# A change to a kernel

A Trainium2 kernel in raw Bass. Each change is traced through the code before it is run; then its result is given, and at the end why.

## The inputs

From the reference program:

~~~python
kernel_name = 'mk_lm_tower_d1_tok_ids1024_r4_e8c4a8'
~~~

The reference program's inputs, by name, type and shape:

~~~text
x: int32 [1, 2048]
L0_tok_weight: float32 [32000, 256]
L0_attn_w_cq: float32 [256, 96]
L0_attn_g_qnorm: float32 [96]
L0_attn_w_dq_nope: float32 [96, 512]
L0_attn_w_dq_rope: float32 [96, 1024]
L0_attn_w_ckv: float32 [256, 32]
L0_attn_g_kvnorm: float32 [32]
L0_attn_w_dk_nope: float32 [32, 512]
L0_attn_w_dv: float32 [32, 512]
L0_attn_w_krope: float32 [256, 64]
L0_attn_w_imp: float32 [256, 1]
L0_attn_w_selk: float32 [256, 1536]
L0_attn_w_selv: float32 [256, 512]
L0_attn_w_wink: float32 [256, 1536]
L0_attn_w_winv: float32 [256, 512]
L0_attn_w_gate: float32 [256, 3]
L0_attn_w_proj: float32 [512, 256]
L0_ffn_router_w: float32 [8, 256]
L0_ffn_w_gate: float32 [8, 512, 256]
L0_ffn_w_up: float32 [8, 512, 256]
L0_ffn_w_down: float32 [8, 256, 512]
~~~

## The kernel

This version passes the check below. Parts that the changes do not touch are left out, as marked.

~~~python
from contextlib import ExitStack
import concourse.bass as bass
from concourse import mybir
F32 = mybir.dt.float32
F32R = mybir.dt.float32r
BF16 = mybir.dt.bfloat16
I32 = mybir.dt.int32
ALU = mybir.AluOpType
ACT = mybir.ActivationFunctionType
AX = mybir.AxisListType
P = 128
T = 2048
C = 256
NT = T // P
KC = C // P
H = 16
NOPE, ROPE, HALF = 32, 64, 32
DQK = NOPE + ROPE
# ... lines 19 to 22 left out
SCALE = float(DQK) ** -0.5
MASKED = -1.0e30
CH = 512
NJ = T // CH
WINDOW, SELECT, LATENT = 0, 1, 2
NB = 3
GATE = {LATENT: 0, SELECT: 1, WINDOW: 2}
QA = DQK + NB
E, F = 8, 512
NG = H // 4
# ... lines 33 to 41 left out
        self.eng, self.sem, self.base, self.n, self.after = eng, sem, base, 0, after
# ... lines 43 to 59 left out
def embed(nc, g, a, x, weight):
# ... lines 61 to 65 left out
    with ExitStack() as ctx:
# ... lines 67 to 73 left out
        rows = tile("tok_rows", [P, NT, C])
# ... lines 75 to 107 left out
        def _(pool):
# ... lines 109 to 116 left out
            cst.add(nc.gpsimd.tensor_copy(g.ident16[:], g.ident[:]))
            cst.add(nc.gpsimd.memset(g.mask_qk[:], 0.0))
            cst.add(nc.gpsimd.memset(g.mask_kq[:], 0.0))
# ... lines 120 to 122 left out
            cst.add(nc.gpsimd.affine_select(out=g.mask_kq[:], in_=g.mask_kq[:], compare_op=ALU.is_ge, fill=MASKED,
                                            base=0, pattern=[[1, P]], channel_multiplier=-1))
            pool.wait_ge(s["idx"], 16)
            for t in range(NT):
                nc.gpsimd.indirect_dma_start(out=rows[:, t, :], out_offset=None, in_=weight,
# ... lines 128 to 139 left out
        def _(act):
# ... lines 141 to 147 left out
            nc.scalar.activation(h0[:].rearrange("p t c -> p (t c)"), rows[:].rearrange("p t c -> p (t c)"),
# ... lines 149 to 162 left out
        def _(dve):
# ... lines 164 to 178 left out
            v.add(nc.vector.tensor_scalar(below[:], rows[:], scale[:, 1:2], -0.5, ALU.mult, ALU.is_lt))
            v.wait()
            v.add(nc.vector.tensor_scalar(rows[:], rows[:], scale[:, 1:2], 0.5, ALU.mult, ALU.is_gt))
            v.wait()
            nc.vector.tensor_tensor(rows[:], rows[:], below[:], ALU.subtract).then_inc(s["tern"], 1)
            dve.wait_ge(s["tern"], 1)
            v.add(nc.vector.tensor_reduce(tsum[:], rows[:], axis=AX.X, op=ALU.add))
# ... lines 186 to 188 left out
            nc.vector.tensor_tensor(g.U[:], rows[:], tsum[:].unsqueeze(2).to_broadcast([P, NT, C]),
# ... lines 190 to 201 left out
def project(nc, g, a):
    with ExitStack() as ctx:
# ... lines 204 to 219 left out
        before = tile("before", [P, P], BF16)
        t1, t2, full = (tile("kr_" + n, [ROPE, CH]) for n in ("t1", "t2", "full"))
# ... lines 222 to 225 left out
        bank = [ctx.enter_context(nc.psum_tensor(f"b_ps{i}", [P, CH], F32)) for i in range(8)]
        s = {k: nc.alloc_semaphore("b_" + k) for k in
             ("w", "wd", "tab", "gain", "whi", "wlo", "tr", "ut", "sm", "smev", "smev1", "v", "std", "rt", "lat", "lt", "lhi", "llo",
              "kt", "kt1", "full", "khi", "klo", "vps", "vf", "vhi", "vlo", "vst0", "vst1", "kst0", "kst1", "nst0", "nst1", "nst2", "arst", "arld",
# ... lines 230 to 382 left out
        def _(act):
# ... lines 384 to 412 left out
            for j in range(NJ):
                act.wait_ge(s["full"], j + 1)
                if j >= 2:
                    act.wait_ge(s[f"kst{j % 2}"], 32)
                nc.scalar.copy(kr_hi[:, j % 2, :], full[:]).then_inc(s["khi"], 1)
# ... lines 418 to 431 left out
        def _(dve):
# ... lines 433 to 467 left out
            for j in range(NJ):
# ... lines 469 to 476 left out
                nc.vector.tensor_tensor(full[:], t1[:], t2[:], ALU.add).then_inc(s["full"], 1)
                dve.wait_ge(s["khi"], j + 1)
                dve.wait_ge(s["full"], j + 1)
                nc.vector.tensor_tensor(kr_lo[:, j % 2, :], full[:], kr_hi[:, j % 2, :].bitcast(F32), ALU.subtract).then_inc(s["klo"], 1)
# ... lines 481 to 498 left out
def select(nc, g, a):
    with ExitStack() as ctx:
# ... lines 501 to 510 left out
        wk = tile("wselk", [P, KC, H * DQK])
        wv = tile("wselv", [P, KC, H * DV])
        ktm = tile("ks_tok", [KEEP, H, DQK])
        krt = tile("ks_rot", [KEEP, H, DQK])
# ... lines 515 to 518 left out
        klo = tile("ks_lo_all", [DQK, H, P], F32R)
        gm = tile("gate_tmp", [P, 8])
        vs = tile("v_sel", [P, H, DV])
        bank = [ctx.enter_context(nc.psum_tensor(f"s_ps{i}", [P, CH], F32)) for i in range(8)]
        s = {k: ctx.enter_context(nc.semaphore("s_" + k)) for k in
             ("w", "t", "p", "v", "flag", "run", "pos", "hot", "sel", "selc", "ks", "rope", "kt", "khi", "klo", "vsc", "vone", "st", "ge", "gx", "c1")}
        block = ctx.enter_context(nc.Block())
        @block.sync
        def _(sp):
# ... lines 528 to 535 left out
            sp.dma_start(g.ks_dram[:, QA:QA + DQK, :].rearrange("h r k -> r h k"), klo[:].bitcast(F32)).then_inc(s["st"], 16)
            sp.wait_ge(s["st"], 32)
        @block.gpsimd
        def _(pool):
# ... lines 540 to 551 left out
            c1.add(nc.gpsimd.memset(g.onehot[DQK:QA, :], 0.0))
            c1.wait()
            c1.add(nc.gpsimd.affine_select(out=g.onehot[DQK:QA, :], in_=g.onehot[DQK:QA, :], compare_op=ALU.not_equal, fill=1.0,
                                           base=0, pattern=[[-1, NB]], channel_multiplier=1))
            c1.wait()
            c1.add(nc.gpsimd.tensor_copy(khi[DQK:QA, :, :].rearrange("r h k -> r (h k)"),
                                         g.onehot[DQK:QA, SELECT:SELECT + 1].to_broadcast([NB, H * P])))
# ... lines 559 to 561 left out
        def _(pe):
# ... lines 563 to 574 left out
            for n in range(4):
# ... lines 576 to 578 left out
                last.then_inc(s["ks"], 1)
            pe.wait_ge(s["rope"], 1)
            for h in range(H):
                last = nc.tensor.transpose(bank[h // 8][0:DQK, (h % 8) * KEEP:(h % 8 + 1) * KEEP], krt[:, h, :], g.ident[0:KEEP, 0:KEEP])
            last.then_inc(s["kt"], 1)
        @block.scalar
        def _(act):
            act.wait_ge(s["ge"], 1)
            nc.scalar.activation(gm[:, 2:5], g.gates[:], ACT.Exp, bias=gm[:, 0:1], accum_out=gm[:, 1:2]).then_inc(s["gx"], 1)
            act.wait_ge(s["ks"], 4)
# ... lines 589 to 595 left out
            for n in range(2):
                for r in range(0, P, KEEP):
                    nc.scalar.copy(khi[0:DQK, 8 * n:8 * n + 8, r:r + KEEP], bank[n][0:DQK, :].rearrange("p (h k) -> p h k", h=8)).then_inc(s["khi"], 1)
        @block.vector
        def _(dve):
# ... lines 601 to 628 left out
            dve.wait_ge(s["ks"], 3)
# ... lines 630 to 633 left out
            x1, x2 = ktm[:, :, NOPE:NOPE + HALF], ktm[:, :, NOPE + HALF:DQK]
# ... lines 635 to 640 left out
            v.add(nc.vector.tensor_copy(krt[:, :, 0:NOPE], ktm[:, :, 0:NOPE]))
            v.wait()
            v.add(nc.vector.tensor_tensor(krt[:, :, NOPE:NOPE + HALF], kt1[:], kt2[:], ALU.subtract))
            nc.vector.tensor_tensor(krt[:, :, NOPE + HALF:DQK], kt3[:], kt4[:], ALU.add).then_inc(s["rope"], 1)
            for n in range(2):
                dve.wait_ge(s["khi"], 2 * n + 2)
                for r in range(0, P, KEEP):
                    nc.vector.tensor_tensor(klo[:, 8 * n:8 * n + 8, r:r + KEEP], bank[n][0:DQK, :].rearrange("p (h k) -> p h k", h=8),
                                            khi[0:DQK, 8 * n:8 * n + 8, r:r + KEEP].bitcast(F32), ALU.subtract).then_inc(s["klo"], 1)
            dve.wait_ge(s["vone"], 2)
            v.add(nc.vector.tensor_tensor(g.v_one[:, :, 2 * DV:3 * DV], vs[:], g.v_one[:, :, DV:2 * DV].bitcast(F32), ALU.subtract))
            v.wait()
def row(b, j):
    out = []
    for d in range(4):
        out += [(b, j, k) for k in range(d * j, d * j + j)] + [(b, j, 4 * j + d)]
    return out
def units():
    w = [row(WINDOW, j) for j in range(NJ)]
    w[1].insert(3, (SELECT, 0, 0))
    w[2].insert(6, (SELECT, 1, 0))
    w[3].insert(11, (SELECT, 3, 0))
    w[3].insert(5, (SELECT, 2, 0))
    return [u for r in w for u in r] + [u for j in range(NJ) for u in row(LATENT, j)]
UNITS = units()
NU = len(UNITS)
HU = UNITS.index((LATENT, 0, 0))
ORDER = (WINDOW, LATENT, SELECT)
LAST_UNIT = {b: max(i for i, u in enumerate(UNITS) if u[0] == b) for b in ORDER}
def outputs():
    first, last = {}, {}
    for i, (b, j, k) in enumerate(UNITS):
        first.setdefault((b, j), i)
        last[b, j] = i
    done = {o: n for n, o in enumerate(sorted(last, key=last.get))}
    late = sorted(last, key=last.get)[-2:]
    owner = {0: (late[0], -1), 1: (late[1], -1)}
    ends = lambda x: last[x[0]] + NU * x[1]
    bank, before = {}, {}
    for o in sorted(first, key=first.get):
        n = min(owner, key=lambda k: ends(owner[k]))
        assert ends(owner[n]) < first[o]
        bank[o], before[o] = n, owner[n]
        owner[n] = (o, 0)
    assert [owner[n][0] for n in (0, 1)] == late
    return done, {i: o for o, i in last.items()}, bank, before
DONE, ENDS, BANK, BEFORE = outputs()
PARTS = ("nope", "x1", "x2")
def max_tasks(h, b, js):
    if b == SELECT:
        return [("max", h, b, q, 0) for q in range(2)]
    return [("max", h, b, q, c) for j in js for q in range(4 * j, 4 * j + 4) for c in range(q // 4 + 1)]
def prep_tasks(g, j):
    return [("prep", g, what, j, part) for what in ("q", "kw") for part in range(3)]
def schedule():
    first = [t for j in range(NJ) for t in prep_tasks(0, j)] + max_tasks(0, SELECT, None) + max_tasks(0, WINDOW, range(NJ)) + [("neg", 0, 1)]
    at = {}
    def spread(h, tasks, lo, hi):
        for n, t in enumerate(tasks):
            at.setdefault((h, lo + n * (hi - lo) // len(tasks)), []).append(t)
    for h in range(H):
        if h + 4 < H:
            spread(h, prep_tasks(h // 4 + 1, h % 4), 1, 19)
        spread(h, max_tasks(h, LATENT, range(NJ)), 9, HU - 5)
        spread(h, [("neg", h, 0)], HU - 5, HU - 4)
        if h + 1 < H:
            spread(h, max_tasks(h + 1, SELECT, None) + max_tasks(h + 1, WINDOW, range(NJ)), HU - 4, NU - 7)
            spread(h, [("neg", h + 1, 1)], NU - 7, NU - 6)
    return first, at
FIRST, AT = schedule()
ALL_X = FIRST + [t for h in range(H) for i in range(NU) for t in AT.get((h, i), ())]
XN = {t: n for n, t in enumerate(ALL_X)}
NX = 3
PREP = [t for t in ALL_X if t[0] == "prep"]
OUTS = {t: n for n, t in enumerate(("out", g, what, j, r) for g in range(NG) for j in range(NJ) for what in ("q", "kw") for r in range(3))}
NO = 3
LAST_MAX = {(t[1], t[2]): XN[t] for t in ALL_X if t[0] == "max"}
XP = {t: n for n, t in enumerate(PREP)}
# ... lines 719 to 724 stand in the diff
SLOTS, LSLOTS = 6, 4
NPROB = 3
def attend(nc, g, a):
    with ExitStack() as ctx:
        tile = lambda n, s, d=F32: ctx.enter_context(nc.sbuf_tensor(n, s, d))
        q_hi = [tile(f"q_hi{i}", [QA, T], F32R) for i in range(2)]
        q_lo = [tile(f"q_lo{i}", [DQK, T], F32R) for i in range(2)]
        kw_hi = [tile(f"kw_hi{i}", [QA, T], F32R) for i in range(2)]
        kw_lo = tile("kw_lo", [DQK, T], F32R)
        k1_hi, k1_lo = tile("k1_hi", [QA, T], F32R), tile("k1_lo", [DQK, T], F32R)
        ks_hi = [tile(f"ks_hi{i}", [QA, P], F32R) for i in range(2)]
        ks_lo = [tile(f"ks_lo{i}", [DQK, P], F32R) for i in range(2)]
        vals = {b: tile(n, [P, NT, P], F32R) for b, n in ((WINDOW, "v_win"), (LATENT, "v_lat"))}
        p_hi, p_lo = tile("p_hi", [P, SLOTS, CH], F32R), tile("p_lo", [P, LSLOTS, CH], F32R)
        prob = tile("prob", [P, NPROB, CH])
        raw_o = tile("raw_o", [P, 2, 3, CH])
        low_sum = tile("low_sum", [P, 2, 2, CH])
        weight = tile("o_weight", [P, 3, CH])
        sums, gates = tile("row_sums", [P, 3, NT]), tile("row_gates", [P, 3, NT])
        mpart = tile("max_part", [P, NT, NJ])
        nm = tile("neg_max", [P, 2 * NT])
        nm_t = tile("neg_max_t", [2 * NT, P], F32R)
        in_u, in_l = tile("in_u", [P, KC, CH], F32R), tile("in_lat", [QL, 2, CH], F32R)
        in_t = tile("in_tab", [P, 5, CH])
        wq, wkw = tile("in_wq", [QL, 2, 3 * P], F32R), tile("in_wkw", [P, 2, KC, 3 * P], F32R)
        turned = tile("turned", [P, 4, CH])
        full = tile("full", [P, NO, CH])
        st_hi, st_lo = tile("st_hi", [P, NO, CH], F32R), tile("st_lo", [P, NO, CH], F32R)
        ps_s = [ctx.enter_context(nc.psum_tensor(f"ps_s{i}", [P, CH], F32)) for i in range(3)]
# ... lines 754 to 760 stand in the diff
        k_hi = {LATENT: [k1_hi] * 2, WINDOW: kw_hi, SELECT: ks_hi}
        k_lo = {LATENT: [k1_lo] * 2, WINDOW: [kw_lo] * 2, SELECT: ks_lo}
        def unit(h, i):
            return NU * h + i + 1
        def back(h, i, lag):
            n = NU * h + i - lag
            return divmod(n, NU) if n >= 0 else None
        def width(i):
            b, j, k = UNITS[i]
            return (max(0, k - 4 * j) * P if b != SELECT else 0), (KEEP if b == SELECT else 0)
        def lower_count(h, i):
            own = LO_DVE if i in LO_DVE else LO_POOL
            return "lo_dve" if own is LO_DVE else "lo_pool", len(own) * h + own.index(i) + 1
        def lower_done(eng, h, i):
            if i < 0:
                h, i = h - 1, i + NU
            if h >= 0:
                name, n = lower_count(h, i)
                eng.wait_ge(s[name], n)
        def wait_unit(eng, name, h, i):
            if unit(h, i) > 0:
                eng.wait_ge(s[name], unit(h, i))
        def output_of(i):
            return ENDS.get(i)
        def read_count(b, j, h):
            return 12 * h + DONE[b, j] + 1
        def low_slot(b):
            return 0 if b == WINDOW else 1
        def low_stored(eng, b, h):
            if b == LATENT or h:
                prev = (SELECT, h) if b == LATENT else (WINDOW if b == WINDOW else LATENT, h - 1)
                low_count(eng, *prev)
                eng.wait_ge(s["o_read"], read_count(prev[0], NJ - 1, prev[1]))
        def low_count(eng, b, h):
            if b == WINDOW:
                eng.wait_ge(s["low0"], 32 * (h + 1))
            else:
                eng.wait_ge(s["low1"], 32 * (2 * h + (1 if b == SELECT else 2)))
        def row_start(part):
            return (0, NOPE, NOPE + HALF)[part]
        def out_number(t, part):
            return OUTS[("out", t[1], t[2], t[3], part)]
        def low_done(eng, n):
            m, k = divmod(n, 6)
            eng.wait_ge(s["low_pool" if k else "low_dve"], 5 * m + k if k else m + 1)
        def full_free(eng, n):
            n -= NO if n % 6 != 3 else 2 * NO
            if n >= 0:
                low_done(eng, n)
        @block.sync
        def _(sp):
            def load_ks(h):
                if h >= 2:
                    wait_unit(sp, "scores", h - 2, LAST_UNIT[SELECT])
                sp.dma_start(ks_hi[h % 2][:].bitcast(F32), g.ks_dram[h, 0:QA, :]).then_inc(s["ks"], 16)
                sp.dma_start(ks_lo[h % 2][:].bitcast(F32), g.ks_dram[h, QA:QA + DQK, :]).then_inc(s["ks"], 16)
            def load_q(h):
                if h >= 2:
                    wait_unit(sp, "scores", h - 2, NU - 1)
                for n, half in enumerate((q_hi, q_lo)):
                    for part in range(3):
                        sp.dma_start(half[h % 2][row_start(part):row_start(part) + NOPE, :].bitcast(F32),
                                     g.q_dram[n, h // 4, part, h % 4 * NOPE:(h % 4 + 1) * NOPE, :]).then_inc(s["q"], 16)
            def load_kw(h, n):
                back_h = (2, 1)[n]
                if h >= back_h:
                    wait_unit(sp, "scores", h - back_h, LAST_UNIT[WINDOW])
                half = (kw_hi[h % 2], kw_lo)[n]
                for part in range(3):
                    sp.dma_start(half[row_start(part):row_start(part) + NOPE, :].bitcast(F32),
                                 g.kw_dram[n, h // 4, part, h % 4 * NOPE:(h % 4 + 1) * NOPE, :]).then_inc(s[("kw", "kw_low")[n]], 16)
            def load_k1(h):
                if h >= 1:
                    wait_unit(sp, "scores", h - 1, LAST_UNIT[LATENT])
                for n, half in enumerate((k1_hi, k1_lo)):
                    sp.dma_start(half[0:NOPE, :].bitcast(F32), g.kn_dram[n, h * NOPE:(h + 1) * NOPE, :]).then_inc(s["k1"], 16)
            def load_v(h, b):
                if h >= 1:
                    wait_unit(sp, "pv", h - 1, LAST_UNIT[b])
                sp.dma_start(vals[b][:, :, DV:3 * DV].bitcast(F32), g.v_dram[0 if b == LATENT else 1, h].rearrange("p (t n) -> p t n", n=2 * DV)
                             ).then_inc(s["v_l" if b == LATENT else "v_w"], 16)
            def load_q_inputs(n):
                j = n % NJ
                if n:
                    sp.wait_ge(s["x_read"], XN[PREP[6 * n - 4]] + 1)
# ... lines 846 to 848 left out
            def load_kw_inputs(n):
                j = n % NJ
                if n:
                    sp.wait_ge(s["x_read"], XN[PREP[6 * n - 1]] + 1)
# ... lines 853 to 860 left out
            def store_out(gr, j, what, part):
                n = OUTS[("out", gr, what, j, part)]
                sp.wait_ge(s["up"], n + 1)
# ... lines 864 to 871 left out
            def store_rows(h, n):
                sp.wait_ge(s["nmax_t"], NEG[("neg", h, n)] + 1)
                for r, b in enumerate((LATENT,) if n == 0 else (WINDOW, SELECT)):
                    sp.dma_start(q_hi[h % 2][DQK + b:DQK + b + 1, :].bitcast(F32).rearrange("o (t q) -> o t q", q=P),
# ... lines 876 to 904 left out
            for n, half in enumerate((k1_hi, k1_lo)):
                sp.dma_start(half[NOPE:DQK, :].bitcast(F32), g.kr_dram[n]).then_inc(s["k1r"], 16)
# ... lines 907 to 925 left out
            for h in range(H):
                gr, j = h // 4 + 1, h % 4
                prep = gr < NG
# ... lines 929 to 934 left out
                if prep:
# ... lines 936 to 945 left out
                if prep:
# ... lines 947 to 953 left out
                if prep:
# ... lines 955 to 975 left out
            store_sums(H - 1, 1)
            load_sums(H - 1)
            store_inverse(H - 1)
            load_weight(H - 1)
            store_output(H - 1)
            sp.wait_ge(s["store"], 16 * H)
        def turn_sum(pool, t):
            if t[0] == "prep" and t[4] == 2:
                n = out_number(t, 1)
                pool.wait_ge(s["turn"], XP[t] // 3 + 1)
                for r, (x, y, op) in enumerate(((0, 2, ALU.subtract), (1, 3, ALU.add))):
                    full_free(pool, n + r)
                    nc.gpsimd.tensor_tensor(full[:, (n + r) % NO, :], turned[:, x, :], turned[:, y, :], op).then_inc(s["back"], 1)
        def turn_low(pool, t):
            if t[0] == "prep" and not (t[2] == "q" and t[4] == 0) and t[4] != 1:
                for part in ((0,) if t[4] == 0 else (1, 2)):
                    n = out_number(t, part)
                    pool.wait_ge(s["up"], n + 1)
                    nc.gpsimd.tensor_tensor(st_lo[:, n % NO, :], full[:, n % NO, :], st_hi[:, n % NO, :].bitcast(F32), ALU.subtract).then_inc(s["low_pool"], 1)
        def lower(eng, h, i):
            c, low = width(i)
            wait_unit(eng, "p_up", h, i)
            wait_unit(eng, "pv", h, i - LSLOTS)
            on_dve = i in LO_DVE
            ns = nc.vector if on_dve else nc.gpsimd
            upper = p_hi[low:P, i % SLOTS, c:CH]
            ns.tensor_tensor(upper if low else p_lo[:, i % LSLOTS, c:CH], prob[low:P, i % NPROB, c:CH],
                             upper.bitcast(F32), ALU.subtract).then_inc(s["lo_dve" if on_dve else "lo_pool"], 1)
        @block.gpsimd
        def _(pool):
            nc.gpsimd.memset(mpart[:], -3.0e38).then_inc(s["set"], 1)
            for b in (WINDOW, LATENT):
                for c in (0, 3 * DV):
                    nc.gpsimd.memset(vals[b][:, :, c:c + DV].bitcast(F32), 1.0).then_inc(s["set"], 1)
            for n, t in enumerate(FIRST):
                turn_sum(pool, t)
                if n:
                    turn_low(pool, FIRST[n - 1])
            for h in range(H):
                for i in range(NU):
                    for t in AT.get((h, i - 1), ()):
                        turn_sum(pool, t)
                    if i in LO_POOL:
                        lower(pool, h, i)
                    for t in AT.get((h, i - 3), ()):
                        turn_low(pool, t)
        def round_up(act, t):
            if t[0] != "prep" or t[4] == 1:
                return
            for part in ((0,) if t[4] == 0 else (1, 2)):
                n = out_number(t, part)
                if n >= NO:
                    act.wait_ge(s[f"st{n % NO}"], 32 * (n // NO))
                if t[2] == "q" and part == 0:
                    act.wait_ge(s["x"], XN[t] + 1)
                    src = ps_x[XN[t] % NX][:]
                elif part == 0:
                    act.wait_ge(s["full"], XP[t] // 6 + 1)
                    src = full[:, n % NO, :]
                else:
                    act.wait_ge(s["back"], 2 * (XP[t] // 3) + part)
                    src = full[:, n % NO, :]
                nc.scalar.copy(st_hi[:, n % NO, :], src).then_inc(s["up"], 1)
        @block.scalar
        def _(act):
            for half in kw_hi:
                nc.scalar.copy(half[DQK:QA, :], g.onehot[DQK:QA, WINDOW:WINDOW + 1].to_broadcast([NB, T])).then_inc(s["ones"], 1)
            nc.scalar.copy(k1_hi[DQK:QA, :], g.onehot[DQK:QA, LATENT:LATENT + 1].to_broadcast([NB, T])).then_inc(s["ones"], 1)
            for t in FIRST:
                round_up(act, t)
            def read_sums(h, i):
                out = output_of(i)
                if out:
                    b, j = out
                    wait_unit(act, "pv", h, i)
                    if j == 0:
                        low_stored(act, b, h)
                    nc.scalar.copy(low_sum[64 * (j % 2):64 * (j % 2) + 64, low_slot(b), j // 2, :], ps_o[BANK[out]][2 * DV:P, :]).then_inc(s["s_read"], 1)
# ... lines 1054 to 1066 stand in the diff
                read_sums(H - 1, i)
        def three(out, hi, lo, xhi, xlo, mid=None, rows=None):
            nc.tensor.matmul(out, hi, xhi, start=True, stop=False)
            if mid:
                mid()
            nc.tensor.matmul(out, hi[0:rows] if rows else hi, xlo, start=False, stop=False)
            return nc.tensor.matmul(out, lo, xhi[0:rows] if rows else xhi, start=False, stop=True)
        FIRST_MX = {}
        for t in ALL_X:
            if t[0] == "max":
                FIRST_MX.setdefault(t[1:3], t)
        def pe_task(pe, t):
            n = XN[t]
            bank = ps_x[n % NX]
            if n >= NX:
                pe.wait_ge(s["x_read"], n - NX + 1)
            if t[0] == "max":
                _, h, b, q, c = t
                par = h % 2
                if t == FIRST_MX[h, b]:
                    pe.wait_ge(s["q"], 96 * (h + 1))
                    name = {SELECT: "ks", WINDOW: "kw", LATENT: "k1"}[b]
                    pe.wait_ge(s[name], (48 if b == WINDOW else 32) * (h + 1))
                    if b == LATENT:
                        pe.wait_ge(s["k1r"], 32)
                if b == SELECT:
                    for r in range(8):
                        last = nc.tensor.matmul(bank[:, r * KEEP:(r + 1) * KEEP], q_hi[par][0:DQK, (8 * q + r) * P:(8 * q + r + 1) * P],
                                                ks_hi[par][0:DQK, 0:KEEP], start=True, stop=True)
                else:
                    w = min(CH, (q + 1) * P - c * CH)
                    diag = c == q // 4
                    last = nc.tensor.matmul(bank[:, 0:w], q_hi[par][0:DQK, q * P:(q + 1) * P], k_hi[b][par][0:DQK, c * CH:c * CH + w],
                                            start=True, stop=not diag)
                    if diag:
                        last = nc.tensor.matmul(bank[:, w - P:w], g.ident16[:], g.mask_qk[:], start=False, stop=True)
            elif t[0] == "prep":
                _, gr, what, j, part = t
                m = NJ * gr + j
                cols = slice(part * P, (part + 1) * P)
                if part == 0:
                    pe.wait_ge(s["in_" + what], 48 * (m + 1))
                    pe.wait_ge(s["w"], 32 * (gr + 1))
                if what == "q":
                    last = three(bank[:], wq[:, 0, cols], wq[:, 1, cols], in_l[:, 0, :], in_l[:, 1, :])
                else:
                    for kc in range(KC):
                        for w in range(2):
                            last = nc.tensor.matmul(bank[:], wkw[:, w, kc, cols], in_u[:, kc, :],
                                                    start=(kc == 0 and w == 0), stop=(kc == KC - 1 and w == 1))
            else:
                _, h, which = t
                pe.wait_ge(s["nmax"], NEG[t] + 1)
                rows = NT * (1 + which)
                last = nc.tensor.transpose(bank[0:rows, 0:P], nm[:, 0:rows], g.ident[:])
            last.then_inc(s["x"], 1)
        def pe_scores(pe, h, i):
            b, j, k = UNITS[i]
            par = h % 2
            if i == 0:
                pe.wait_ge(s["rows_w"], 32 * (h + 1))
                pe.wait_ge(s["kw_low"], 48 * (h + 1))
# ... lines 1129 to 1141 stand in the diff
                pe.wait_ge(s["v_w" if b == WINDOW else "v_l"], 16 * (h + 1))
            lower_done(pe, h, i)
            out, back_h = BEFORE[b, j]
            if k == 0 and h + back_h >= 0:
                pe.wait_ge(s["o_read"], read_count(*out, h + back_h))
                pe.wait_ge(s["s_read"], read_count(*out, h + back_h))
            bank = ps_o[BANK[b, j]]
            c, low = width(i)
            w = vals[b][:, k, :] if b != SELECT else g.v_one[:, h, :]
            last = nc.tensor.matmul(bank[:, c:CH], w, p_hi[:, i % SLOTS, c:CH], start=(k == 0), stop=bool(low))
            if not low:
                last = nc.tensor.matmul(bank[:, c:CH], w, p_lo[:, i % LSLOTS, c:CH], start=False, stop=output_of(i) is not None)
            last.then_inc(s["pv"], 1)
        @block.tensor
        def _(pe):
            for t in FIRST:
                pe_task(pe, t)
            pe.wait_ge(s["set"], 5)
            pe.wait_ge(s["ones"], 3)
            for h in range(H):
                for i in range(NU):
                    pe_scores(pe, h, i)
                    tasks = AT.get((h, i), ())
                    for n, t in enumerate(tasks or [None]):
                        if t:
                            pe_task(pe, t)
                        if n == 0 and back(h, i, PV_LAG):
                            pe_values(pe, *back(h, i, PV_LAG))
            for i in range(NU - PV_LAG, NU):
                pe_values(pe, H - 1, i)
        def dve_task(dve, t):
            n = XN[t]
            bank = ps_x[n % NX]
            if t[0] == "max":
                _, h, b, q, c = t
                dve.wait_ge(s["x"], n + 1)
                if b == SELECT:
                    ins = nc.vector.tensor_reduce(nm[:, NT + 8 * q:NT + 8 * q + 8],
                                                  bank[:].rearrange("p (q k) -> p q k", k=KEEP), axis=AX.X, op=ALU.max, negate=True)
                else:
                    w = min(CH, (q + 1) * P - c * CH)
                    ins = nc.vector.tensor_reduce(mpart[:, q, c:c + 1], bank[:, 0:w], axis=AX.X, op=ALU.max)
                ins.then_inc(s["x_read"], 1)
                if n == LAST_MAX[h, b] and b != SELECT:
                    dve.wait_ge(s["x_read"], n + 1)
                    nc.vector.tensor_reduce(nm[:, 0:NT], mpart[:], axis=AX.X, op=ALU.max, negate=True).then_inc(s["nmax"], 1)
            elif t[0] == "neg":
                _, h, which = t
                dve.wait_ge(s["x"], n + 1)
                if which == 0:
                    dve.wait_ge(s["rows_w"], 32 * (h + 1))
                elif h:
                    dve.wait_ge(s["rows_l"], 16 * h)
                rows = NT * (1 + which)
                nc.vector.tensor_copy(nm_t[0:rows, :], bank[0:rows, 0:P]).then_inc(s["x_read"], 1)
                dve.wait_ge(s["x_read"], n + 1)
                dve.sem_inc(s["nmax_t"], 1)
            else:
                _, gr, what, j, part = t
                m = NJ * gr + j
                dve.wait_ge(s["x"], n + 1)
                if part == 0:
                    dve.wait_ge(s["in_" + what], 48 * (m + 1))
                tab = in_t
                if part == 0:
                    o = out_number(t, 0)
                    if what == "q":
                        dve.wait_ge(s["up"], o + 1)
                        nc.vector.tensor_tensor(st_lo[:, o % NO, :], bank[:], st_hi[:, o % NO, :].bitcast(F32), ALU.subtract).then_inc(s["low_dve"], 1)
                        low_done(dve, o)
                        dve.sem_inc(s["x_read"], 1)
                    else:
                        full_free(dve, o)
                        nc.vector.tensor_tensor(full[:, o % NO, :], bank[:], tab[:, 4, :], ALU.mult).then_inc(s["x_read"], 1)
                        dve.wait_ge(s["x_read"], n + 1)
                        dve.sem_inc(s["full"], 1)
                else:
                    k = 0 if what == "q" else 2
                    cos, sin = tab[:, k, :], tab[:, k + 1, :]
                    x = XP[t] // 3
                    if part == 1:
                        if x:
                            dve.wait_ge(s["back"], 2 * x)
                        nc.vector.tensor_tensor(turned[:, 0, :], bank[:], cos, ALU.mult)
                        nc.vector.tensor_tensor(turned[:, 1, :], bank[:], sin, ALU.mult).then_inc(s["x_read"], 1)
                    else:
                        nc.vector.tensor_tensor(turned[:, 2, :], bank[:], sin, ALU.mult)
                        nc.vector.tensor_tensor(turned[:, 3, :], bank[:], cos, ALU.mult).then_inc(s["x_read"], 1)
                        dve.wait_ge(s["x_read"], n + 1)
                        dve.sem_inc(s["turn"], 1)
        def dve_output(dve, h, i):
            out = output_of(i)
            if out is None:
                return
            b, j = out
            br = ORDER.index(b)
            wait_unit(dve, "pv", h, i)
            dve.wait_ge(s["s_read"], read_count(b, j, h))
            if DONE[out] == 0 and h >= 2:
                dve.wait_ge(s["store"], 16 * (h - 1))
            nc.vector.tensor_tensor(raw_o[j * DV:(j + 1) * DV, h % 2, br, :], ps_o[BANK[out]][DV:2 * DV, :],
                                    low_sum[64 * (j % 2):64 * (j % 2) + DV, low_slot(b), j // 2, :], ALU.add).then_inc(s["o_read"], 1)
        def dve_finish(dve, h, step):
            if step == 0:
                dve.wait_ge(s["gset"], NB)
                dve.wait_ge(s["sums"], 16 * (h + 1))
                nc.vector.reciprocal(sums[:], sums[:]).then_inc(s["inv"], 1)
                dve.wait_ge(s["inv"], 2 * h + 1)
                nc.vector.tensor_tensor(sums[:], sums[:], gates[:], ALU.mult).then_inc(s["inv"], 1)
            elif step <= 3:
                br = step - 1
                if br == 0:
                    dve.wait_ge(s["weight"], 64 * (h + 1))
                    dve.wait_ge(s["o_read"], 12 * (h + 1))
                o = raw_o[:, h % 2, br, :]
                nc.vector.tensor_tensor(o, o, weight[:, br, :], ALU.mult).then_inc(s["norm"], 1)
            else:
                br = step - 3
                dve.wait_ge(s["norm"], 3 * h + br + 1)
                if br == 2:
                    dve.wait_ge(s["done"], 2 * h + 1)
                nc.vector.tensor_tensor(raw_o[:, h % 2, 0, :], raw_o[:, h % 2, 0, :], raw_o[:, h % 2, br, :], ALU.add).then_inc(s["done"], 1)
        FINISH = {12: 0, 18: 1, 20: 2, 22: 3, 24: 4, 26: 5}
        @block.vector
        def _(dve):
            for b in range(NB):
                r = ORDER.index(b)
                nc.vector.tensor_copy(gates[:, r, :], g.gates[:, GATE[b]:GATE[b] + 1].to_broadcast([P, NT])).then_inc(s["gset"], 1)
            dve.wait_ge(s["set"], 1)
            for t in FIRST:
# ... lines 1272 to 1277 stand in the diff
                        lower(dve, h, i - 1)
                    if back(h, i, PV_LAG):
                        dve_output(dve, *back(h, i, PV_LAG))
                    if h and i in FINISH:
                        dve_finish(dve, h - 1, FINISH[i])
                if NU - 1 in LO_DVE:
                    lower(dve, h, NU - 1)
            for i in range(NU - PV_LAG, NU):
                dve_output(dve, H - 1, i)
            for step in range(6):
                dve_finish(dve, H - 1, step)
def mix(nc, g, a):
    with ExitStack() as ctx:
        tile = lambda n, s, d=F32: ctx.enter_context(nc.sbuf_tensor(n, s, d))
        KB = H * DV // P
        o = tile("o_in", [P, 2, KB, CH])
        h0 = tile("h0_in", [P, NT, C])
        wp = tile("wp", [P, KB, C])
        wp_hi, wp_lo = tile("wp_hi", [P, KB, C], F32R), tile("wp_lo", [P, KB, C], F32R)
        rw = tile("rw", [P, KC, E])
        rw_hi, rw_lo = tile("rw_hi", [P, KC, E], F32R), tile("rw_lo", [P, KC, E], F32R)
        o_hi, o_lo = tile("o_hi", [P, 2, KB, CH], F32R), tile("o_lo", [P, 2, KB, CH], F32R)
        stats = tile("bn", [P, NT, 6])
        mv = tile("bn_mv", [P, NT, 2])
        rstd = tile("rstd2", [P, NT])
        x2 = tile("x2", [P, NT, C])
        logit = tile("logit", [P, NT, E])
        h1 = tile("h1", [P, NT, C])
        x_hi, x_lo = tile("x2T_hi", [P, KC, T], F32R), tile("x2T_lo", [P, KC, T], F32R)
        sc = {n: tile("sm_" + n, [P, NT, E]) for n in ("rest", "dist", "fac", "keep", "ex", "tie", "order")}
        top = {n: tile("st_" + n, [P, NT]) for n in ("m1", "m2", "t", "sum")}
        hot = tile("hot12", [P, 2, NT, E])
        w12 = tile("w12", [P, 2, NT])
        N2 = 2 * NT
        zrow = tile("zrow", [P, C])
        strict = tile("r_strict", [P, P])
        seg = tile("r_seg", [P, E, NT])
        both, incl, excl = (tile("r_" + n, [P, E, NT]) for n in ("both", "incl", "excl"))
        full256, itile, bound, iota_b = tile("r_full256", [P, E]), tile("r_itile", [P, NTL]), tile("r_bound", [P, NCOL + 1]), tile("r_iota_b", [P, P])
        tokid, dummy = tile("r_tokid", [P, NT]), tile("r_dummy", [P, 1])
        cnt, ntile, cum, base, zero8 = (tile("r_" + n, [P, E]) for n in ("cnt", "ntile", "cum", "base", "zero8"))
        cmp = tile("r_cmp", [P, E, E])
        teq, tef = tile("r_teq", [P, NTL, E]), tile("r_tef", [P, NTL])
        slotpos = tile("r_slotpos", [P, E, NT])
        prod = tile("r_prod", [P, 2, NT, E])
        slot, sa, sb = (tile("r_" + n, [P, N2]) for n in ("slot", "sa", "sb"))
        ge = tile("r_ge", [P, N2, NCOL + 1])
        oha = tile("r_oha", [P, N2, NCOL])
        ohb = o_hi[:].rearrange("p a k (b c) -> p (a k b) c", c=P)
        w_hi, w_lo = tile("r_w_hi", [P, N2], F32R), tile("r_w_lo", [P, N2], F32R)
        vals = tile("r_vals", [P, N2, 3, NCOL], F32R)
        empty, idf = tile("r_empty", [P, NCOL]), tile("r_idf", [P, NCOL])
        bank = [ctx.enter_context(nc.psum_tensor(f"m_ps{i}", [P, CH], F32)) for i in range(8)]
        s = {k: ctx.enter_context(nc.semaphore("m_" + k)) for k in
             ("o0", "o1", "w", "rw", "h0", "whi", "wlo", "ohi", "olo", "y", "h1", "v", "var", "rt", "x2", "xt", "xhi", "xlo", "lg", "ord", "ex", "exd",
              "zero", "x2st", "h1st", "both", "excl", "rank", "ohb", "inv")}
        block = ctx.enter_context(nc.Block())
        @block.sync
        def _(sp):
            sp.dma_start(wp[:], a["w_proj"].rearrange("(k p) n -> p k n", p=P)).then_inc(s["w"], 16)
            heads = g.o_dram.rearrange("(k f) (j r) q -> f j r k q", f=P // DV, j=NJ)
            for n in range(NJ):
                if n >= 2:
                    sp.wait_ge(s["olo"], n - 1)
                for f in range(P // DV):
                    sp.dma_start(o[f * DV:(f + 1) * DV, n % 2], heads[f, n]).then_inc(s["o%d" % (n % 2)], 16)
                if n == 0:
                    sp.dma_start(h0[:].rearrange("p t c -> p (t c)"), g.h0_dram).then_inc(s["h0"], 16)
            sp.wait_ge(s["zero"], 1)
            sp.dma_start(g.x2_dram[T:T + P, :], zrow[:]).then_inc(s["x2st"], 16)
            for acc in g.acc_dram:
                sp.dma_start(acc[T:T + P, :], zrow[:]).then_inc(s["h1st"], 16)
            for j in range(NJ):
                sp.dma_start(g.acc_dram[1][j * CH:(j + 1) * CH, :].rearrange("(t p) c -> p t c", p=P),
                             zrow[:].unsqueeze(1).to_broadcast([P, CH // P, C])).then_inc(s["h1st"], 16)
            for j in range(NJ):
                c = slice(4 * j, 4 * j + 4)
# ... lines 1355 to 1472 left out
        def _(dve):
# ... lines 1474 to 1535 left out
            def gate(scores, m, best, weight, n, banned):
                step(nc.vector.tensor_reduce(m, scores, axis=AX.X, op=ALU.max))
                step(nc.vector.tensor_tensor(sc["tie"][:], scores, wide(m), ALU.is_equal))
# ... lines 1539 to 1611 left out
def experts(nc, g, a, out):
    with ExitStack() as ctx:
# ... lines 1614 to 1636 left out
        def _(sp):
# ... lines 1638 to 1645 left out
            rows = lambda t, j: t[j * CH:(j + 1) * CH, :].rearrange("(t p) c -> p t c", p=P)
            for j in range(NJ):
                for q in range(HT):
                    sp.dma_start(fin[q][:, 4 * j:4 * j + 4, :], rows(g.acc_dram[q], j)).then_inc(s[f"fin{j}"], 16)
            for j in range(NJ):
                sp.wait_ge(s["sum"], j + 1)
                sp.dma_start(rows(out[0], j), fin[0][:, 4 * j:4 * j + 4, :]).then_inc(s["out"], 16)
# ... lines 1653 to 1816 left out
def layer(nc, a, out):
# ... lines 1818 to 1824 left out
    g.v_dram, g.ks_dram = scratch("v", 2, H, P, NT * 2 * DV), scratch("ks", H, QA + DQK, P)
# ... lines 1826 to 1829 left out
    with ExitStack() as ctx:
        tile = lambda n, s, d=F32: ctx.enter_context(nc.sbuf_tensor(n, s, d))
        g.ident, g.ones = tile("ident", [P, P]), tile("ones", [P, P])
        g.ident16, g.mask_qk, g.mask_kq = tile("ident16", [P, P], BF16), tile("mask_qk", [P, P], BF16), tile("mask_kq", [P, P], BF16)
        g.gates, g.onehot = tile("gates", [P, 3]), tile("onehot", [QA, NB])
        with ExitStack() as mid:
            g.v_one = mid.enter_context(nc.sbuf_tensor("v_one", [P, H, P], F32R))
# ... lines 1837 to 1867 left out
def head_layout(q_nope, q_rope, k_window):
    import numpy as np
    rows = lambda w: np.asarray(w).reshape(w.shape[0], NG, 4, -1)
    parts = lambda n, x: np.concatenate([p.reshape(p.shape[0], NG, 1, 4 * p.shape[3]) for p in (n, x[..., 0:HALF], x[..., HALF:ROPE])], axis=2)
    flat = lambda w: w.reshape(w.shape[0], NG * 3 * P)
    kw = rows(k_window)
    return {"wq_all": flat(parts(rows(q_nope), rows(q_rope))), "wkw_all": flat(parts(kw[..., 0:NOPE], kw[..., NOPE:DQK]))}
def expert_layout(gate, up, down):
    import numpy as np
    rows = lambda w: np.asarray(w).transpose(0, 2, 1).reshape(E, KC, P, F).transpose(0, 2, 1, 3).reshape(E, P, KC * F)
    cols = np.asarray(down).transpose(0, 2, 1).reshape(E, FB, P, C).transpose(0, 2, 1, 3).reshape(E, P, FB * C)
    return {"experts_w": np.concatenate([rows(gate), rows(up), cols], axis=2)}
def kernel(**inputs):
# ... lines 1881 to 1894 left out
    with nc.allow_non_contiguous_dma(reason="small index, router and row loads"):
# ... lines 1896 to 1898 left out
~~~

## The check

Each version is built for the chip and then run in the instruction-level simulator with its race detector on. The run must end, and the outputs must be finite and agree with the reference within bounds. A version can fail by a data race, a semaphore race, a deadlock, NaN or inf, wrong values, a read of memory that it has not written, or a refusal by the build. The simulator fills memory that was never written with NaN and refuses most reads of bytes that still belong to an earlier tile.

## Change 1, to the kernel above

~~~diff
--- before.py
+++ after.py
@@ -719,6 +719,7 @@
 NEG = {t: n for n, t in enumerate(t for t in ALL_X if t[0] == "neg")}
 PIN = [(g, j) for g in range(NG) for j in range(NJ)]
 CAUSAL = [i for i in range(NU) if UNITS[i][0] != SELECT]
+DIAG = [i for i in CAUSAL if UNITS[i][2] >= 4 * UNITS[i][1]]
 LO_DVE = sorted(CAUSAL[2::4] + [i for i in range(NU) if UNITS[i][0] == SELECT])
 LO_POOL = [i for i in range(NU) if i not in LO_DVE]
 PV_LAG = 4
@@ -754,7 +755,7 @@
         ps_o = [ctx.enter_context(nc.psum_tensor(f"ps_o{i}", [P, CH], F32)) for i in range(2)]
         ps_x = [ctx.enter_context(nc.psum_tensor(f"ps_x{i}", [P, CH], F32)) for i in range(NX)]
         s = {k: ctx.enter_context(nc.semaphore("h_" + k)) for k in
-             ("scores", "p_full", "p_up", "lo_pool", "lo_dve", "pv", "x", "x_read", "turn", "back", "full", "up", "low_dve", "low_pool", "nmax", "nmax_t",
+             ("scores", "p_full", "p_up", "lo_pool", "lo_dve", "cut", "pv", "x", "x_read", "turn", "back", "full", "up", "low_dve", "low_pool", "nmax", "nmax_t",
               "o_read", "s_read", "low0", "low1", "sums", "inv", "inv_st", "weight", "norm", "done", "store", "set", "ones", "gset", "k1r",
               "ks", "q", "kw", "kw_low", "k1", "v_w", "v_l", "rows_w", "rows_l", "in_q", "in_kw", "w", "st0", "st1", "st2")}
         block = ctx.enter_context(nc.Block())
@@ -1054,13 +1055,20 @@
             for h in range(H):
                 for i in range(NU):
                     c, low = width(i)
-                    wait_unit(act, "scores", h, i)
+                    for t in AT.get((h, i - 1), ()):
+                        if t[0] == "prep" and t[2] == "q" and t[4] == 0:
+                            round_up(act, t)
+                    if i in DIAG:
+                        act.wait_ge(s["cut"], len(DIAG) * h + DIAG.index(i) + 1)
+                    else:
+                        wait_unit(act, "scores", h, i)
                     lower_done(act, h, i - NPROB)
                     nc.scalar.activation(prob[low:P, i % NPROB, c:CH], ps_s[i % 3][low:P, c:CH], ACT.Exp, scale=SCALE).then_inc(s["p_full"], 1)
                     wait_unit(act, "pv", h, i - SLOTS)
                     nc.scalar.activation(p_hi[:, i % SLOTS, c:CH], ps_s[i % 3][:, c:CH], ACT.Exp, scale=SCALE).then_inc(s["p_up"], 1)
                     for t in AT.get((h, i - 2), ()):
-                        round_up(act, t)
+                        if t[0] != "prep" or t[2] != "q" or t[4]:
+                            round_up(act, t)
                     if back(h, i, PV_LAG):
                         read_sums(*back(h, i, PV_LAG))
             for i in range(NU - PV_LAG, NU):
@@ -1129,13 +1137,11 @@
             if i == HU:
                 pe.wait_ge(s["rows_l"], 16 * (h + 1))
             col, _ = width(i)
-            diag = b != SELECT and k >= 4 * j
             wait_unit(pe, "p_up", h, i - 3)
             qs, ks = slice(j * CH + col, (j + 1) * CH), slice(k * P, (k + 1) * P)
             bank = ps_s[i % 3]
-            mid = (lambda: nc.tensor.matmul(bank[:, col:col + P], g.ident16[:], g.mask_kq[:], start=False, stop=False)) if diag else None
             aug = DQK + b + 1
-            three(bank[:, col:CH], k_hi[b][par][0:aug, ks], k_lo[b][par][:, ks], q_hi[par][0:aug, qs], q_lo[par][:, qs], mid, DQK).then_inc(s["scores"], 1)
+            three(bank[:, col:CH], k_hi[b][par][0:aug, ks], k_lo[b][par][:, ks], q_hi[par][0:aug, qs], q_lo[par][:, qs], rows=DQK).then_inc(s["scores"], 1)
         def pe_values(pe, h, i):
             b, j, k = UNITS[i]
             if j == 0 and k == 0 and b != SELECT:
@@ -1272,6 +1278,11 @@
                 dve_task(dve, t)
             for h in range(H):
                 for i in range(NU):
+                    if i in DIAG:
+                        wait_unit(dve, "scores", h, i)
+                        c = width(i)[0]
+                        cut = ps_s[i % 3][:, c:c + P]
+                        nc.vector.tensor_tensor(cut, cut, g.mask_kq[:], ALU.add).then_inc(s["cut"], 1)
                     for t in AT.get((h, i), ()):
                         dve_task(dve, t)
                     if i - 1 in LO_DVE:
~~~

### Trace

1. The hunks, in diff order.
 - `DIAG` lists the causal units whose key block lies on the diagonal.
 - A semaphore `cut` is added to the attend block.
 - ACT: `round_up` for prep tasks "q" part 0 moves from lag 2, after the exps, to lag 1, before them. On `DIAG` units the `scores` wait becomes a `cut` wait.
 - PE: the mask matmul is dropped from `three`; `rows=DQK` is now passed by name.
 - DVE: at the top of unit i in `DIAG` it waits for `scores` and adds `g.mask_kq` in place to `ps_s[i % 3][:, c:c + P]`, incrementing `cut`.

2. `DIAG` by hand. Row (WINDOW, 0) gives units 0 to 3, all diagonal. Row (WINDOW, 1) with its inserted SELECT fills 4 to 12: k = 0, 4, 1, SELECT, 5, 2, 6, 3, 7, so 5, 8, 10 and 12 are diagonal. Row 2 starts at 13: k = 0, 1, 8, 2, 3, 9, SELECT, 4, 5, 10, 6, 7, 11, so 15, 18, 22 and 25. Four per row and eight rows give 32. The test `UNITS[i][2] >= 4 * UNITS[i][1]` equals the removed `diag`, and `CAUSAL` excludes SELECT.

3. Is the mask the same? The old matmul was ident16.T @ mask_kq into `col:col + P`. The new add covers `c:c + P` with `c = width(i)[0]`, the same column. For k = 4j+3, c = 384 and the slice ends at 512, inside the bank. The mask stays keys by queries, and exp(SCALE * -1e30) is 0 as before. Values agree.

4. Operand legality. The output is fp32 in PSUM; the inputs are one PSUM tensor and one bf16 SBUF tensor. The Trainium skill's PSUM page allows VectorE 4-byte writes and at most one PSUM tensor input. The output and PSUM input are the identical access pattern, element by element, with no shifted overlap. `mask_kq` is filled by GpSimd in `embed`, and the old mask matmul already read it.

5. The PE call. `three(out, hi, lo, xhi, xlo, mid=None, rows=None)` receives `rows=DQK`. The first matmul keeps `aug` rows with `start=True`, the second cuts `hi` to 96 rows and the third cuts `xhi` to 96 with `stop=True`. The group still opens and closes over `col:CH`, and the increment sits on its last matmul.

6. Can DVE and another engine meet in a score bank? PE for unit i increments `scores`; DVE waits for `unit(h, i)` before its add. ACT waits for `cut` of i before both exps. PE reuses the bank at i+3 after `p_up` of i, which follows `cut`. At h=0, i=0: scores 1, cut 1, p_up 1, then unit 3 writes bank 0. Unit 5 is the fifth diagonal, so cut 5. At h=15 the last diagonal waits for 32*15+32 = 512. Only DVE increments `cut`, in loop order, one per instruction. Neighbouring DVE instructions do not read the cut result. No conflict and no ambiguous wait appears.

7. Does ACT lose its order behind PE on a `DIAG` unit? Columns beyond the first 128 are read by ACT but untouched by DVE. `cut` rises only after DVE saw `scores`, so PE's completion precedes these reads too.

8. Why does the round_up move? DVE's "q" part 0 task waits `up` from ACT, and ACT now waits on DVE. The six prep tasks spread over 1 to 19 land at 1, 4, 7, 10, 13 and 16. The q part 0 task is at unit 1. DVE does cut 1, then waits `up`. With the old lag ACT would reach it only after exp of unit 3, which needs cuts 2 and 3: a cycle. The new placement runs it at ACT unit 2 before the `cut` wait. ACT unit 1 needs cut 1, already issued. The `x` it needs comes from PE after scores 1, and PE does not need DVE's unit 1 task for that. The cycle is broken.

9. Is the `up` numbering kept? For one head the order is q0 at ACT unit 2, q2's pair (outputs 1, 2) at 9, kw0 at 12, and the kw pair at 18. The next q0 is in the next head at 2. This is ascending output number. The two filters are exact complements, and a `neg` tuple of length 3 short-circuits at `t[0] != "prep"`. The store wait for slot n-3 concerns kw0 of the previous head, rounded at its unit 12, long before.

10. Other DVE waits ahead of a cut, each checked for need of a later ACT unit.
 - `lower(i - 1)` needs p_up(i-1), whose cut is earlier, and pv(i-5), issued in PE unit i-1.
 - `dve_output` of i-4 needs `s_read`, issued by ACT after exp i, whose cut precedes it in the same DVE iteration.
 - That ACT unit also runs round_up of tasks at i-2, needing `full` from DVE i-2 or `back` from GpSimd iteration i-1, which needs p_up only up to i-2.
 - `back` for the kw part 1 task at 13 comes from GpSimd iteration 8.

11. Are the finishing waits on DMA traffic safe? DVE unit 12 waits `sums` after cut 12 and lower 11; ACT may then run through 14, because 13 and 14 are not diagonal, so GpSimd's iteration 13 can finish. DVE unit 18 waits `weight`; 19 to 21 are not diagonal, so ACT continues to 21. The sync queue's exact order is left out; the printed helpers show loads waiting for `scores` of earlier heads only.

12. At the head edge, does DVE cut (h, 0) hold anything that PE scores (h, 0) needs? PE needs `rows_w`, from the neg task at NU-7 of the previous head, and p_up three units back, whose last possible DVE lower was earlier. For i = HU, `rows_l` follows the neg task at HU-5. DVE has passed both by then.

13. The one new semaphore is small beside the 256 on the core, of which some are reserved, and no buffer grows. The riskiest access is the in-place add on `ps_s[i % 3]`, closed by `scores` before it and `act.wait_ge(s["cut"], ...)` after it. The riskiest wait is DVE's `up` at unit 1, closed by the lag-1 round_up. The forecast is a pass, with a little doubt left for the unprinted sync order.

Verdict before the run: it passes the check (chance of passing: 88 in 100).

### Result

The version passed the check. It also gave the right result on a Trainium2 chip.

## Why change 1 passed

A near version deadlocked:

~~~text
DeadlockException: Deadlock detected!
simulate(): machine quiescent with 44 timeline(s) still parked — deadlock:
  core 0 I-14113: parked on SemWait { wait: SyncWait { sync_type: semaphore, id: 144, ant_name: Some("h_p_up"), wait_mode: sem_ge_imm, wait_value: Some(3), wait_reg: None }, receive_overhead_ns: 29 }
  core 0 I-14136: 
~~~

From that version to this one:

~~~diff
--- before.py
+++ after.py
@@ -1056,4 +1056,7 @@
                 for i in range(NU):
                     c, low = width(i)
+                    for t in AT.get((h, i - 1), ()):
+                        if t[0] == "prep" and t[2] == "q" and t[4] == 0:
+                            round_up(act, t)
                     if i in DIAG:
                         act.wait_ge(s["cut"], len(DIAG) * h + DIAG.index(i) + 1)
@@ -1065,5 +1068,6 @@
                     nc.scalar.activation(p_hi[:, i % SLOTS, c:CH], ps_s[i % 3][:, c:CH], ACT.Exp, scale=SCALE).then_inc(s["p_up"], 1)
                     for t in AT.get((h, i - 2), ()):
-                        round_up(act, t)
+                        if t[0] != "prep" or t[2] != "q" or t[4]:
+                            round_up(act, t)
                     if back(h, i, PV_LAG):
                         read_sums(*back(h, i, PV_LAG))
~~~

`DIAG` units add a new loop of engines: ACT's exps wait for `cut`, and DVE's task queue can itself wait for ACT. The tight spot is the "q" part 0 prep task at unit 1. DVE issues the cuts of units 0 and 1, then stops at `dve.wait_ge(s["up"], o + 1)`. That `up` comes from ACT's `round_up`.

In the near version `round_up` runs only under `AT.get((h, i - 2), ())`, at ACT unit 3 after both exps. ACT unit 2 first needs `cut` 3, which DVE issues only at its unit 2. Neither moves, and `p_up` stops at 2.

The parked wait `h_p_up` with value 3 fits. It is likely PE at unit 5, where `wait_unit(pe, "p_up", h, i - 3)` asks for unit 2, since DVE is stuck earlier and unit 2's `lower` belongs to DVE. The message does not name the engine.

The passing version differs only in running that one `round_up` under `AT.get((h, i - 1), ())`, before ACT's `cut` wait of unit 2. It needs `x` from PE's unit 1, which does not depend on `cut` 3.

The deciding rule comes from the code: an engine's earlier wait holds back the increments that follow it in its stream. The bank itself is ordered by `scores` before the add and `cut` before ACT's read.

The trace in hindsight. The forecast was right, and step 8 decided it: it derives the very cycle of the near version, DVE held at `up` while ACT needs the cuts of units 2 and 3.

Step 11 is false in "loads waiting for `scores` of earlier heads only": `load_v` waits for `pv` of an earlier head, and `load_q_inputs` and `load_kw_inputs` wait for `x_read`. That step also rested on the left-out sync order, and it did not examine `low_stored`, where ACT waits for `low0` or `low1`. The pass settles these doubts for the simulator, and the chip gave the right result.

The counts of 32 diagonals per head, the final `cut` of 512 and the task units 1, 4, 7, 10, 13, 16 recount correctly.

To carry over. When one engine's loop gains a wait on a second engine that already waits on the first, place each existing cross-wait at its unit number and check that its increment is issued before the new wait that depends on the blocked engine.
